# A change to a kernel

A Trainium2 kernel in raw Bass. Each change is traced through the code before it is run; then its result is given, and at the end why.

## The inputs

From the reference program:

~~~python
kernel_name = 'mk_xattn_ffn_d1_seqx_r8_02c0a2'
~~~

The reference program's inputs, by name, type and shape:

~~~text
x: float32 [4, 256, 128]
ctx_512: float32 [4, 64, 64]
L0_xattn_Wk: float32 [128, 128]
L0_xattn_bk: float32 [128]
L0_xattn_Wq: float32 [128, 128]
L0_xattn_bq: float32 [128]
L0_xattn_Wv: float32 [128, 128]
L0_xattn_bv: float32 [128]
L0_xattn_Wck: float32 [64, 128]
L0_xattn_bck: float32 [128]
L0_xattn_Wcq: float32 [128, 128]
L0_xattn_bcq: float32 [128]
L0_xattn_Wcv: float32 [64, 128]
L0_xattn_bcv: float32 [128]
L0_xattn_Wp: float32 [128, 128]
L0_xattn_bp: float32 [128]
L0_ffn_Wr: float32 [128, 32]
L0_ffn_br: float32 [32]
L0_ffn_Wg_s: float32 [128, 64]
L0_ffn_bg_s: float32 [64]
L0_ffn_Wu_s: float32 [128, 64]
L0_ffn_bu_s: float32 [64]
L0_ffn_Wd_s: float32 [64, 128]
L0_ffn_bd_s: float32 [128]
L0_ffn_Wg: float32 [32, 128, 64]
L0_ffn_bg: float32 [32, 64]
L0_ffn_Wu: float32 [32, 128, 64]
L0_ffn_bu: float32 [32, 64]
L0_ffn_Wd: float32 [32, 64, 128]
L0_ffn_bd: float32 [32, 128]
~~~

## The kernel

This version passes the check below. Parts that the changes do not touch are left out, as marked.

~~~python
from contextlib import ExitStack
import concourse.bass as bass
from concourse import mybir
F32 = mybir.dt.float32
F32R = mybir.dt.float32r
BF16 = mybir.dt.bfloat16
ACT = mybir.ActivationFunctionType
ALU = mybir.AluOpType
AX = mybir.AxisListType
P = 128
BATCH, SEQ, C = 4, 256, 128
CTX, CTX_C = 64, 64
HEADS, D = 16, 8
GROUP = 4
GROUPS = HEADS // GROUP
STEPS = BATCH * GROUPS
TOKENS = BATCH * SEQ
CTX_KEYS = BATCH * CTX
TILES = TOKENS // P
CHUNK = 512
CHUNKS = TOKENS // CHUNK
PARTS = 3
QUERY_PARTS, KEY_PARTS = (0, 1, 0), (0, 0, 1)
NORM_GROUPS = ((0, 2), (2, 4), (4, 8))
SHIFT_ROW = PARTS * GROUP * D
ROWS = SHIFT_ROW + GROUP
PART = GROUP * D
RING = 4
EXPERTS, TOP, INNER = 32, 8, 64
SPREADS = 4
SPREAD_UNITS = 4
PAIRS = EXPERTS // 2
UNITS = PAIRS + 1
SHARED = PAIRS
SCALE = float(1.0 / D ** 0.5)
LN_EPS = 1e-5
MASKED = -1e30
BIAS_GATE, BIAS_UP = 0, UNITS
BIAS_Q, BIAS_K, BIAS_CQ, BIAS_CK = range(2 * UNITS, 2 * UNITS + 4)
BIAS_ROWS = 2 * UNITS + 4
ORDER = ((1, BIAS_K), (0, BIAS_Q), (2, BIAS_CQ))
LEAD = 6
LAST = 4
WORK = ([(u, c) for c in range(CHUNKS) for u in range(LEAD)]
        + [(u, c) for u in range(LEAD, UNITS - LAST) for c in range(CHUNKS)]
        + [(u, c) for c in range(CHUNKS) for u in range(UNITS - LAST, UNITS)])
ITEMS = len(WORK)
assert WORK[-1][0] == SHARED
SLOTS = 6
ROUND_STEP = STEPS - SLOTS
LAST_USE = {u: max(n for n, e in enumerate(WORK) if e[0] == u) for u in range(UNITS)}
FIRST_USE = {u: min(n for n, e in enumerate(WORK) if e[0] == u) for u in range(UNITS)}
SPLIT_AT = {LAST_USE[u - SLOTS] + 4: u for u in range(SLOTS, UNITS)}
CHUNK_DONE = [max(n for n, e in enumerate(WORK) if e[1] == c) for c in range(CHUNKS)]
assert all(n < FIRST_USE[u] for n, u in SPLIT_AT.items()) and len(SPLIT_AT) == UNITS - SLOTS
B_NAT0, B_NATC, B_NAT1, B_ST, B_OUT, B_MISC = 0, 1, 2, 4, 6, 7
B_GATE, B_UP, B_WIDE = 0, 2, 4
B_QKC, B_VALUE, B_BIAS, B_CK = 4, 7, 2, 3
B_CV = B_OUT
FIRST_BATCHES = 2
def build(nc, x, ctx, w, out):
    with ExitStack() as stack:
        def sb(name, shape, dt=F32, until=None):
            return (until or stack).enter_context(nc.sbuf_tensor(name, shape, dt))
        def sem(name):
            return stack.enter_context(nc.semaphore(name))
        psum = stack.enter_context(nc.psum_tensor("psum", [P, 8, CHUNK], F32))
# ... lines 68 to 124 left out
        with ExitStack() as attention:
# ... lines 126 to 130 left out
            key_blocks = sb("key_blocks", [P, RING, GROUP, SEQ], F32R, until=attention)
            ckey_blocks = sb("ckey_blocks", [P, GROUPS, BATCH, GROUP, CTX], F32R, until=attention)
            ckey_rows = sb("ckey_rows", [P, GROUPS, CTX_KEYS], F32R, until=attention)
            spread_f = sb("spread_f", [P, SPREAD_UNITS, P], until=attention)
# ... lines 135 to 144 left out
        in_k_bias = sem("in_k_bias")
        in_ctx = sem("in_ctx")
        in_w_ck = sem("in_w_ck")
        in_w_cv = sem("in_w_cv")
        in_w_kq = sem("in_w_kq")
        in_w_cqv = sem("in_w_cqv")
        in_w_p = sem("in_w_p")
        in_wide = sem("in_wide")
        in_bp = sem("in_bp")
        in_router = sem("in_router")
        in_down_bias = sem("in_down_bias")
        in_ffn = [sem(f"in_ffn{k}") for k in range(SLOTS)]
        placed_k = [[sem(f"placed_k{k}_{g}") for g in range(GROUPS)] for k in range(2)]
        pool_placed_k = {g: sem(f"pool_placed_k{g}") for g in range(1, GROUPS)}
        placed_q = [[sem(f"placed_q{k}_{g}") for g in range(GROUPS)] for k in range(2)]
        placed_ck = [sem(f"placed_ck{g}") for g in range(GROUPS)]
        stored = sem("stored")
        have_mask = sem("have_mask")
        rows_set = sem("rows_set")
        bias_rows_set = sem("bias_rows_set")
        b_down_set = sem("b_down_set")
        pool_ckey_blocks_set = sem("pool_ckey_blocks_set")
        ckey_rows_set = sem("ckey_rows_set")
        zeroed = sem("zeroed")
        have_ident = sem("have_ident")
        have_causal = sem("have_causal")
        have_spread = sem("have_spread")
        g_chain = sem("g_chain")
        have_rstd = sem("have_rstd")
        have_x_bp = sem("have_x_bp")
        selected = sem("selected")
        y_added = sem("y_added")
        ffn_lo = sem("ffn_lo")
        pool_lo_done = sem("pool_lo_done")
        v_chain = sem("v_chain")
        var_ready = sem("var_ready")
        x_normed = sem("x_normed")
        have_idents = sem("have_idents")
        w_qkv_split = sem("w_qkv_split")
        have_bias_cols = sem("have_bias_cols")
        have_ffn_bias = sem("have_ffn_bias")
        have_ctxT = sem("have_ctxT")
        ck_split = sem("ck_split")
# ... lines 188 to 193 left out
        v_ckey_blocks_set = sem("v_ckey_blocks_set")
        a_ckey_blocks_set = sem("a_ckey_blocks_set")
        fill_set = sem("fill_set")
        have_neg_mean = sem("have_neg_mean")
# ... lines 198 to 224 left out
        exp_done = sem("exp_done")
# ... lines 226 to 259 left out
        def row(v):
            return v.rearrange("(o n) -> o n", o=1)
        def bank(n, cols=CHUNK):
            return psum[:, n, 0:cols]
        def tokens(b, tile=None):
            lo = b * SEQ + (tile or 0) * P
            return slice(lo, lo + (SEQ if tile is None else P))
        TAIL = ("y_turn", "project", "x2_turn", "router")
# ... lines 268 to 297 left out
        LAST_ITEM = ITEMS - 1
        POOL_LO = [*range(8), LAST_ITEM - 2]
        VECTOR_LO = [n for n in range(LAST_ITEM) if n not in POOL_LO]
        def projected(b, n, half):
            if n == 0:
                return keys[:, half, tokens(b)]
            return queries[:, half, b, n - 1, :]
        def product_bank(b, n):
            if b < FIRST_BATCHES:
                return bank(B_QKC + n, SEQ)
            half = n % 2
            return psum[:, B_MISC, SEQ * half:SEQ * (half + 1)]
        def value_bank(b):
            half = b >= FIRST_BATCHES
            return psum[:, B_VALUE, SEQ * half:SEQ * (half + 1)]
        def lo_done(n):
            if n in POOL_LO:
                return pool_lo_done, POOL_LO.index(n) + 1
            return hid_lo_done, VECTOR_LO.index(n) + 1
        def routed(n):
            return sum(u != SHARED for u, _ in WORK[:n])
        def rows_of(n):
            return slice(INNER if WORK[n][0] == SHARED else 0, P)
        HALF = CHUNK // 2
        HALVES = (slice(0, HALF), slice(HALF, CHUNK))
        block = stack.enter_context(nc.Block())
        def rows_of_part(part):
            return slice(part, SHIFT_ROW, PARTS)
        def keys_of(b, g):
            if b == 0 and g:
                return pool_placed_k[g], 48
            return placed_k[b % 2][g], 48 * (b // 2 + (b % 2 == 1 or g == 0))
        def place_keys(eng, b, g, parts=range(PARTS)):
            mine = slice(PART * g, PART * (g + 1))
            for part in parts:
                half = KEY_PARTS[part]
                eng.dma_start(key_rows[rows_of_part(part), b % 2, g, :].bitcast(F32),
                              keys[mine, half, tokens(b)].bitcast(F32)).then_inc(keys_of(b, g)[0], 16)
        def place_queries(eng, b, g, parts=range(PARTS)):
            mine = slice(PART * g, PART * (g + 1))
            for part in parts:
                half = QUERY_PARTS[part]
                eng.dma_start(query_rows[rows_of_part(part), b % 2, g, :, :].bitcast(F32),
                              queries[mine, half, b, :, :].bitcast(F32)).then_inc(placed_q[b % 2][g], 16)
        def place_ctx_keys(eng, g):
            for part, half in enumerate(KEY_PARTS):
                eng.dma_start(ckey_rows[rows_of_part(part), g, :].bitcast(F32),
                              ckeys[PART * g:PART * (g + 1), half, :].bitcast(F32)).then_inc(placed_ck[g], 16)
        def key_block(i, j):
            b, g = divmod(i, GROUPS)
            return (key_blocks[0:ROWS, i % RING, j, :], key_rows[0:ROWS, b % 2, g, :].bitcast(F32),
                    head_mask[0:ROWS, j:j + 1])
        def ckey_block(g, j):
            return (ckey_blocks[0:ROWS, g, :, j, :],
                    ckey_rows[0:ROWS, g, :].rearrange("p (b k) -> p b k", b=BATCH).bitcast(F32),
                    head_mask[0:ROWS, j:j + 1])
# ... lines 354 to 382 left out
        def _(sp):
            def load_x(k):
                lo, hi = NORM_GROUPS[k]
                sp.dma_start(x_sb[:, lo:hi, :], x_t[:, lo:hi, :]).then_inc(in_x[k], 16)
# ... lines 387 to 396 left out
            for n, name in enumerate(("bv", "bcv")):
                sp.dma_start(b_wide[:, n, :], row(w[name]).to_broadcast([P, C])).then_inc(in_wide, 16)
            sp.wait_ge(bias_rows_set, 1)
            for name, r0 in (("bg", BIAS_GATE), ("bu", BIAS_UP)):
# ... lines 401 to 419 left out
            sp.dma_start(b_down[2 * EXPERTS:2 * EXPERTS + 1, :], row(w["bd_s"])).then_inc(in_down_bias, 16)
            sp.dma_start(b_wide[:, 2, :], row(w["bp"]).to_broadcast([P, C])).then_inc(in_bp, 16)
            sp.dma_start(b_r[:, :], row(w["br"]).to_broadcast([P, EXPERTS])).then_inc(in_router, 16)
            place_batch(sp, 2)
            for u in range(SLOTS // 2):
# ... lines 425 to 433 left out
        def _(pool):
            chained = [0]
            def chain(ins):
                chained[0] += 1
                ins.then_inc(g_chain, 1)
                pool.wait_ge(g_chain, chained[0])
# ... lines 440 to 446 left out
            def first_rstd(k):
                lo, hi = NORM_GROUPS[k]
                pool.wait_ge(var_ready, k + 1)
                pool.tensor_tensor(rstd[:, lo:hi], var_eps[:, lo:hi], minus_half[:, 0:hi - lo],
                                   ALU.pow).then_inc(have_rstd, 1)
# ... lines 452 to 455 left out
            pool.wait_ge(x_normed, NORM_GROUPS[0][1])
            pool.memset(value[:, :, :, D:D + 1], 1.0).then_inc(zeroed, 1)
            pool.memset(ckey_rows[:, :, :].bitcast(F32), -1.0).then_inc(ckey_rows_set, 1)
            chain(pool.memset(cvalue[:, :, :, :], 0.0))
            first_rstd(1)
            pool.wait_ge(ck_rounded, 1)
            pool.wait_ge(ck_split, 1)
            pool.wait_ge(ckey_rows_set, 1)
            place_ctx_keys(pool, 0)
            pool.wait_ge(qkc_rounded, 1)
            pool.wait_ge(qkc_split, 1)
            place_keys(pool, 0, 1)
            first_rstd(2)
            place_ctx_keys(pool, 1)
            place_keys(pool, 0, 2)
            pool.wait_ge(have_rstd, 3)
            pool.memset(cvalue[0:CTX, :, :, D:D + 1], 1.0).then_inc(zeroed, 1)
            pool.wait_ge(zeroed, 2)
            pool.memset(cvalue[CTX:P, :, :, 32 + D:32 + D + 1], 1.0).then_inc(zeroed, 1)
            place_ctx_keys(pool, 2)
            place_keys(pool, 0, 3)
            place_ctx_keys(pool, 3)
            def expand_ctx(g):
                pool.wait_ge(placed_ck[g], 48)
                for j in range(GROUP):
                    blocks, rows, mine = ckey_block(g, j)
                    pool.tensor_tensor(blocks, rows, mine.unsqueeze(2).to_broadcast([ROWS, BATCH, CTX]),
                                       ALU.mult).then_inc(pool_ckey_blocks_set, 1)
            pool.wait_ge(have_mask, 1)
            pool.wait_ge(zeroed, 3)
            expand_ctx(2)
            pool.wait_ge(pool_ckey_blocks_set, GROUP)
            def add_bp(b):
                for t in (2 * b, 2 * b + 1):
                    ins = pool.tensor_tensor(x_sb[:, t, :], x_sb[:, t, :], b_wide[:, 2, :], ALU.add)
                ins.then_inc(have_x_bp, 1)
            def make_spread(k):
                if k:
                    pool.wait_ge(spread_copied, k)
                body = spread_f[:, :, :].rearrange("p u (e i) -> p u e i", e=2)
                chain(pool.memset(spread_f[:, :, :], 0.0))
                for half in range(2):
                    ins = pool.affine_select(out=body, in_=body, compare_op=ALU.not_equal, fill=1.0,
                                             base=-EXPERTS * half - 2 * SPREAD_UNITS * k,
                                             pattern=[[-2, SPREAD_UNITS], [-1, 2], [0, INNER]],
                                             channel_multiplier=1)
                    if half == 0:
                        chain(ins)
                ins.then_inc(have_spread, 1)
            def split_unit(u):
                k = u % SLOTS
                pool.wait_ge(ffn_rounded, u + 1)
                ins = pool.tensor_tensor(w_ffn_lo[:, k, :, :], w_ffn[:, k, :, :], w_ffn_hi[:, k, :, :].bitcast(F32),
                                         ALU.subtract).then_inc(ffn_lo, 1)
            def add_y(i):
                b, g = divmod(i, GROUPS)
                pool.wait_ge(normalized, i + 1)
                if g == 0 and b >= 2:
                    pool.wait_ge(t_y, b - 1)
                pool.tensor_tensor(y_nat[:, b % 2, :, PART * g:PART * (g + 1)],
                                   o_norm[:, i % 2, 0:2 * PART].rearrange("p (t c) -> p t c", t=2),
                                   o_norm[:, i % 2, 2 * PART:4 * PART].rearrange("p (t c) -> p t c", t=2),
                                   ALU.add).then_inc(y_added, 1)
            def tail(name, b):
                if name == "project":
                    pool.wait_ge(var2_ready, b + 1)
                    pool.tensor_tensor(rstd[:, 2 * b:2 * b + 2], var_eps[:, 2 * b:2 * b + 2], minus_half[:, 0:2],
                                       ALU.pow).then_inc(have_rstd, 1)
            for i in range(STEPS):
                pool.wait_ge(exp_done, 4 * i + 2)
                for_k0 = probs[:, i % 2, 0:2, :].rearrange("p c (j q) -> p (c j) q", j=2)[:, :, 0:P]
                pool.affine_select(out=for_k0, in_=for_k0, compare_op=ALU.is_ge, fill=0.0, base=0,
                                   pattern=[[0, GROUP], [1, P]], channel_multiplier=-1).then_inc(selected, 1)
                pool.wait_ge(exp_done, 4 * i + 3)
                for_k1 = probs[:, i % 2, 2, :].rearrange("p (j q) -> p j q", j=GROUP)
                pool.affine_select(out=for_k1, in_=for_k1, compare_op=ALU.is_ge, fill=0.0, base=0,
                                   pattern=[[0, GROUP], [1, P]], channel_multiplier=-1).then_inc(selected, 1)
                if i >= 2:
                    add_y(i - 2)
                for name, b in tail_at.get(i, ()):
                    tail(name, b)
                if i == 0:
                    pool.wait_ge(selected, 2)
                    expand_ctx(3)
                    pool.wait_ge(pool_ckey_blocks_set, 2 * GROUP)
                    chain(pool.memset(route[:, :, :, :], 0.0))
                    pool.memset(route[:, :, :, 2 * EXPERTS:2 * EXPERTS + 1], 1.0).then_inc(zeroed, 1)
                if i in (3, 5, 7, 9):
                    if i == 3:
                        pool.wait_ge(in_bp, 16)
                        pool.wait_ge(x_normed, TILES)
                    add_bp(i // 2 - 1)
                if i < BATCH:
                    pass
                elif i % 2 and i // 2 - 2 < SPREADS:
                    make_spread(i // 2 - 2)
                if ROUND_STEP <= i < ROUND_STEP + SLOTS:
                    split_unit(i - ROUND_STEP)
            add_y(STEPS - 2)
            add_y(STEPS - 1)
            def lower_half(n):
                pool.wait_ge(hid_rounded, n + 1)
                if n >= 3:
                    pool.wait_ge(m_down, n - 2)
                pool.tensor_tensor(hid_lo[:, n % 3, :], hid[:, n % 3, :], hid_hi[:, n % 3, :].bitcast(F32),
                                   ALU.subtract).then_inc(pool_lo_done, 1)
            for n in POOL_LO[:-1]:
                if ("project", BATCH - 1) in [beside.get((n, slot)) for slot in "ABC"]:
                    tail("project", BATCH - 1)
                lower_half(n)
            for u in range(SLOTS, UNITS):
                split_unit(u)
            lower_half(POOL_LO[-1])
        @block.scalar
        def _(act):
            act.dma_start(ctx_sb[:, :, :], ctx.rearrange("(h a) k c -> (a k) h c", a=2)).then_inc(in_ctx, 16)
            act.dma_start(w_ctx[:, 0, :], w["Wck"]).then_inc(in_w_ck, 16)
            for name, r0 in (("bq", BIAS_Q), ("bcq", BIAS_CQ)):
                act.dma_start(qkc_bias[r0 - BIAS_Q:r0 - BIAS_Q + 1, :], row(w[name])).then_inc(in_q_bias, 16)
            def expand(i):
                b, g = divmod(i, GROUPS)
                if i == 0:
                    act.wait_ge(have_mask, 1)
                act.wait_ge(*keys_of(b, g))
                if i >= RING:
                    act.wait_ge(m_st, 4 * (i - RING) + 4)
                for j in (2, 3):
                    blocks, rows, mine = key_block(i, j)
                    act.activation(blocks, rows, ACT.Identity, scale=mine).then_inc(a_blocks_set, 1)
            def expand_ctx(g):
                act.wait_ge(placed_ck[g], 48)
                for j in (2, 3):
                    blocks, rows, mine = ckey_block(g, j)
                    act.activation(blocks, rows, ACT.Identity, scale=mine).then_inc(a_ckey_blocks_set, 1)
            def copy_hi(dst, src, done):
                act.copy(dst, src).then_inc(done, 1)
            act.wait_ge(t_ctx, 1)
            act.copy(ctxT[:, :, 1, :], psum[0:CTX_C, B_VALUE, 0:CTX_KEYS]
                     .rearrange("p (b k) -> p b k", b=BATCH)).then_inc(have_ctxT2, 1)
            act.wait_ge(in_w_kq, 32)
            for n in (1, 0):
                ins = act.copy(w_qkv_hi[:, n, :], w_qkv[:, n, :])
            ins.then_inc(w_qkv_rounded, 1)
            def round_x(b):
                act.wait_ge(t_x, b + 1)
                copy_hi(xT_hi[:, tokens(b)], bank(b % 2, SEQ), xT_rounded)
            def round_qkc(b, n):
                bias = ORDER[n][1]
                act.wait_ge(m_qkc, 3 * b + max(n, b >= FIRST_BATCHES) + 1)
                act.activation(projected(b, n, 0), product_bank(b, n), ACT.Identity,
                               bias=bias_cols[:, bias:bias + 1]).then_inc(qkc_rounded, 1)
            round_x(0)
            for b in range(FIRST_BATCHES):
# ... lines 609 to 617 left out
                if b == 0:
# ... lines 619 to 622 left out
                    expand(0)
                    expand_ctx(0)
                    expand(1)
            def shift(i):
                b, g = divmod(i, GROUPS)
                act.wait_ge(t_max, i + 1)
                act.copy(query_rows[SHIFT_ROW:ROWS, b % 2, g, :, :],
                         psum[0:GROUP, B_MISC, :].rearrange("p (s n) -> p s n", s=2)).then_inc(shift_placed, 1)
            def exps(i, parts):
                if i >= 2:
                    act.wait_ge(m_out, i - 1)
                for c in parts:
                    act.wait_ge(m_st, 4 * i + c + 1)
                    act.activation(probs[:, i % 2, c, :], bank(B_ST + c % 2), ACT.Exp,
                                   scale=SCALE).then_inc(exp_done, 1)
            def copy_out(i):
                act.wait_ge(m_out, i + 1)
                if i >= 2:
                    act.wait_ge(t_out, i - 1)
                act.copy(o_sb[:, i % 2, :], bank(B_OUT)).then_inc(o_copied, 1)
            def round_unit(u):
                k = u % SLOTS
                act.wait_ge(in_ffn[k], 48 * (u // SLOTS + 1))
                if u >= SLOTS:
                    act.wait_ge(m_down, LAST_USE[u - SLOTS] + 1)
                act.copy(w_ffn_hi[:, k, :, :], w_ffn[:, k, :, :]).then_inc(ffn_rounded, 1)
            def tail(name, b):
                if name == "x_pair":
                    act.wait_ge(t_x, b + 1)
                    copy_hi(xT_hi[:, CHUNK:TOKENS], bank(B_MISC), xT_rounded)
                if name == "keys_queries":
                    round_qkc(b, 0)
                    round_qkc(b, 1)
                if name == "cross_values":
                    act.wait_ge(m_v, b + 1)
                    round_qkc(b, 2)
                if name == "y_turn":
                    act.wait_ge(t_y, b + 1)
                    copy_hi(yT_hi[:, :], bank(B_MISC, SEQ), yT_rounded)
                if name == "x2_turn":
                    act.wait_ge(t_x2, b + 1)
                    copy_hi(xT_hi[:, tokens(b)], bank(B_MISC, SEQ), x2T_rounded)
                if name == "route_turn":
                    act.wait_ge(t_route, b + 1)
                    act.copy(routeT[:, tokens(b)], bank(B_MISC, SEQ)).then_inc(routeT_ready, 1)
            def tail_rest(name, b):
                if name == "router":
                    act.wait_ge(logits_ready, b + 1)
                    act.activation(exp_neg[:, :, :], logits[:, :, :], ACT.Exp, scale=-1.0).then_inc(exp_neg_ready, 1)
            def norm(t):
                act.activation(x1[:, t, :], x_sb[:, t, :], ACT.Identity, scale=rstd[:, t:t + 1],
                               bias=neg_mean[:, t:t + 1]).then_inc(x_normed, 1)
            shift(0)
            expand_ctx(1)
            expand(2)
            for i in range(STEPS):
                exps(i, (0,))
                if i == 0:
                    act.wait_ge(have_neg_mean, 1)
                    for t in range(*NORM_GROUPS[2]):
                        norm(t)
                if i + 1 < STEPS:
                    shift(i + 1)
                exps(i, (1,))
                if i + 3 < STEPS:
                    expand(i + 3)
                if i == 6:
                    act.wait_ge(in_w_p, 16)
                    act.copy(w_qkv_hi[:, 4, :], w_qkv[:, 4, :]).then_inc(w_qkv_rounded, 1)
                    act.wait_ge(in_router, 32)
                    copy_hi(w_r_hi[:, :], w_r[:, :], w_r_rounded)
                    act.wait_ge(in_down_bias, 48)
                    copy_hi(b_down_hi[:, :], b_down[:, :], b_down_rounded)
                if ROUND_STEP <= i < ROUND_STEP + SLOTS:
                    round_unit(i - ROUND_STEP)
                if i % 2 and 0 <= i // 2 - 3 < SPREADS:
                    k = i // 2 - 3
                    act.wait_ge(have_spread, k + 1)
                    act.copy(spread[:, SPREAD_UNITS * k:SPREAD_UNITS * (k + 1), :],
                             spread_f[:, :, :]).then_inc(spread_copied, 1)
                exps(i, (2, 3))
                for name, b in tail_at.get(i, ()):
                    tail(name, b)
# ... lines 706 to 711 left out
            def left_over(n, slot):
                name, b = beside.get((n, slot), ("", 0))
                if name == "attend":
                    copy_out(b)
                tail(name, b)
                name, b = v_beside.get((n, slot), ("", 0))
                if name == "router":
                    tail_rest(name, b)
# ... lines 720 to 724 left out
            for g in range(GROUPS):
                act.wait_ge(placed_ck[g], 48)
            for g in range(1, GROUPS):
                act.wait_ge(pool_placed_k[g], 48)
# ... lines 729 to 766 left out
        def _(dve):
            chained = [0]
            def chain(ins):
                chained[0] += 1
                ins.then_inc(v_chain, 1)
                dve.wait_ge(v_chain, chained[0])
            def norm_stats(src, tiles, done):
                for k in range(tiles.start, tiles.stop):
                    ins = dve.bn_stats(stats[:, k, :], src[:, k, :])
                chain(ins)
                for k in range(tiles.start, tiles.stop):
                    ins = dve.bn_aggr(moments[:, k, :], stats[:, k, :])
                chain(ins)
                dve.tensor_scalar(var_eps[:, tiles], moments[:, tiles, 1], LN_EPS, None, ALU.add).then_inc(done, 1)
            def lo_half(dst, src, hi, done):
                return dve.tensor_tensor(dst, src, hi.bitcast(F32), ALU.subtract).then_inc(done, 1)
            def stats_of(k):
                dve.wait_ge(in_x[k], 16)
                norm_stats(x_sb, slice(*NORM_GROUPS[k]), var_ready)
            def norm(k):
                dve.wait_ge(have_rstd, k + 1)
                for t in range(*NORM_GROUPS[k]):
                    dve.tensor_scalar(x1[:, t, :], x_sb[:, t, :], moments[:, t, 0:1], rstd[:, t:t + 1],
                                      ALU.subtract, ALU.mult).then_inc(x_normed, 1)
            def expand(i):
                b, g = divmod(i, GROUPS)
                dve.wait_ge(*keys_of(b, g))
                if i >= RING:
                    dve.wait_ge(m_st, 4 * (i - RING) + 4)
                for j in (0, 1):
                    blocks, rows, mine = key_block(i, j)
                    dve.tensor_scalar(blocks, rows, mine, None, ALU.mult).then_inc(v_blocks_set, 1)
            def expand_ctx(g):
                dve.wait_ge(placed_ck[g], 48)
                for j in (0, 1):
                    blocks, rows, mine = ckey_block(g, j)
                    dve.tensor_scalar(blocks, rows, mine, None, ALU.mult).then_inc(v_ckey_blocks_set, 1)
            def lo_weights(n):
                return dve.tensor_tensor(w_qkv_lo[:, n, :], w_qkv[:, n, :], w_qkv_hi[:, n, :].bitcast(F32),
                                         ALU.subtract)
# ... lines 807 to 810 left out
            chain(dve.tensor_reduce(head_mask[:, :], ident[:, 0:SHIFT_ROW].rearrange("p (j r) -> p j r", j=GROUP),
                                    AX.X, ALU.add))
            dve.tensor_tensor(head_mask[:, :], head_mask[:, :], ident[:, SHIFT_ROW:ROWS], ALU.add).then_inc(have_mask, 1)
            dve.wait_ge(have_ctxT2, 1)
            dve.tensor_copy(ctxT[:, :, 0, :],
# ... lines 816 to 820 left out
            def value_add(dst, src, which, done):
                dve.tensor_tensor(dst, src, which, ALU.add).then_inc(done, 1)
            def split_x(b):
                dve.wait_ge(xT_rounded, b + 1)
                lo_half(xT_lo[:, tokens(b)], bank(b % 2, SEQ), xT_hi[:, tokens(b)], xT_split)
            def split_qkc(b, n):
                bias = ORDER[n][1]
                dve.wait_ge(qkc_rounded, 3 * b + max(n, b >= FIRST_BATCHES) + 1)
                dve.scalar_tensor_tensor(out=projected(b, n, 1), in0=product_bank(b, n),
                                         scalar=bias_cols[:, bias:bias + 1],
                                         in1=projected(b, n, 0).bitcast(F32),
                                         op0=ALU.add, op1=ALU.subtract).then_inc(qkc_split, 1)
            def values(b):
                dve.wait_ge(m_v, b + 1)
                if b == 0:
                    dve.wait_ge(in_wide, 32)
                    dve.wait_ge(zeroed, 1)
                value_add(value[:, 2 * b:2 * b + 2, :, 0:D],
                          value_bank(b).rearrange("p (t h d) -> p t h d", t=2, h=HEADS),
                          b_wide[:, 0, :].rearrange("p (h d) -> p h d", h=HEADS).unsqueeze(1)
                          .to_broadcast([P, 2, HEADS, D]), have_value)
# ... lines 842 to 862 left out
            def cvalues():
                dve.wait_ge(m_cv, 1)
                dve.wait_ge(zeroed, 3)
                for h in range(2):
                    rows = slice(CTX * h, CTX * (h + 1))
                    src = psum[rows, B_CV, :].rearrange("p (b q e d) -> p b q e d", b=BATCH, e=2, d=D)[:, :, :, h, :]
                    wide = b_wide[rows, 1, :].rearrange("p (q e d) -> p q e d", e=2, d=D)[:, :, h, :]
                    value_add(cvalue[rows, :, :, 32 * h:32 * h + D], src,
                              wide.unsqueeze(1).to_broadcast([CTX, BATCH, HEADS // 2, D]), have_cvalue)
            def maxima(i, outputs=-1):
# ... lines 873 to 875 left out
                def tile_0():
                    dve.tensor_reduce(to[:, 0, :], bank(B_NAT0).rearrange("p (j k) -> p j k", j=GROUP),
                                      AX.X, ALU.max).then_inc(max_done, 1)
                def tile_1():
                    dve.tensor_reduce(to[:, 1, :],
                                      psum[:, B_NAT1:B_NAT1 + 2, :].rearrange("p k (j c) -> p j k c", j=GROUP),
                                      AX.XY, ALU.max).then_inc(max_done, 1)
                def context():
                    dve.tensor_reduce(to[:, 2:4, :],
                                      bank(B_NATC).rearrange("p (t j k) -> p t j k", t=2, j=GROUP),
                                      AX.X, ALU.max).then_inc(max_done, 1)
                dve.wait_ge(m_nat, 3 * i + 1)
                tile_0()
# ... lines 889 to 903 left out
            def normalize(i):
                turned = bank(B_MISC).rearrange("p (j d) -> p j d", d=32)
                dve.wait_ge(t_out, i + 1)
                chain(dve.reciprocal(r_den[:, :].unsqueeze(2), turned[:, :, D:D + 1]))
                if i >= 2:
                    dve.wait_ge(y_added, i - 1)
                dve.tensor_tensor(o_norm[:, i % 2, :].rearrange("p (j d) -> p j d", d=D), turned[:, :, 0:D],
                                  r_den[:, :].unsqueeze(2).to_broadcast([P, 16, D]), ALU.mult)\
                   .then_inc(normalized, 1)
            def tail(name, b):
                mine = slice(2 * b, 2 * b + 2)
                if name == "x_pair":
                    dve.wait_ge(xT_rounded, b + 1)
                    lo_half(xT_lo[:, CHUNK:TOKENS], bank(B_MISC), xT_hi[:, CHUNK:TOKENS], xT_split)
                if name == "keys_queries":
                    split_qkc(b, 0)
                    split_qkc(b, 1)
                if name == "cross_values":
                    split_qkc(b, 2)
                    values(b)
                if name == "y_turn":
                    dve.wait_ge(yT_rounded, b + 1)
                    lo_half(yT_lo[:, :], bank(B_MISC, SEQ), yT_hi[:, :], yT_split)
                if name == "project":
                    dve.wait_ge(m_proj, b + 1)
                    dve.wait_ge(have_x_bp, b + 1)
                    dve.tensor_tensor(x1[:, mine, :], bank(B_MISC, SEQ).rearrange("p (t c) -> p t c", t=2),
                                      x_sb[:, mine, :], ALU.add).then_inc(x1_ready, 1)
                if name == "x2_turn":
                    dve.wait_ge(x2T_rounded, b + 1)
                    lo_half(xT_lo[:, tokens(b)], bank(B_MISC, SEQ), xT_hi[:, tokens(b)],
                            x2T_split)
                if name == "router":
                    dve.wait_ge(m_router, b + 1)
                    dve.tensor_tensor(logits[:, :, :], bank(B_MISC, 2 * EXPERTS).rearrange("p (t e) -> p t e", t=2),
                                      b_r[:, :].unsqueeze(1).to_broadcast([P, 2, EXPERTS]),
                                      ALU.add).then_inc(logits_ready, 1)
# ... lines 941 to 954 left out
            def long_part(name, b):
                mine = slice(2 * b, 2 * b + 2)
                if name == "norm":
                    dve.wait_ge(have_rstd, len(NORM_GROUPS) + b + 1)
                    for t in range(2):
                        k = 2 * b + t
                        dve.tensor_scalar(x2_norm[:, t, :], x1[:, k, :], moments[:, k, 0:1], rstd[:, k:k + 1],
                                          ALU.subtract, ALU.mult).then_inc(x2_normed, 1)
                if name == "weights":
                    chain(dve.tensor_reduce(top_sum[:, :], top[:, :, :], AX.X, ALU.add))
# ... lines 965 to 972 left out
                    if b == 0:
                        dve.wait_ge(zeroed, 4)
                    to = route[:, b % 2, :, :]
                    chain(dve.tensor_copy(to[:, :, 0:EXPERTS].bitcast(F32R), affinity[:, :, :]))
# ... lines 977 to 979 left out
            dve.tensor_copy(bias_cols[:, 0:2 * UNITS],
                            psum[:, B_BIAS, GROUP:GROUP + 2 * UNITS]).then_inc(have_ffn_bias, 1)
            dve.wait_ge(have_mask, 1)
            expand(0)
            expand_ctx(0)
# ... lines 985 to 989 left out
            dve.scalar_tensor_tensor(out=neg_mean[:, rest], in0=moments[:, rest, 0], scalar=-1.0, in1=rstd[:, rest],
                                     op0=ALU.mult, op1=ALU.mult).then_inc(have_neg_mean, 1)
            expand(1)
            expand_ctx(1)
# ... lines 994 to 1020 left out
            def residual(c, part, turned, done):
                first = (CHUNK * c + part.start) // P
                tiles = slice(first, first + (part.stop - part.start) // P)
                dve.wait_ge(t_ffn, done)
                dve.tensor_tensor(result[:, tiles, :], turned.rearrange("p (t h) -> p t h", h=C),
                                  x1[:, tiles, :], ALU.add).then_inc(result_ready, 1)
            def left_over(n, slot):
                name, b = v_beside.get((n, slot), ("", 0))
                if name == "norm":
                    long_part(name, b)
                name, b = beside.get((n, slot), ("", 0))
                if name == "turn_out":
                    normalize(b)
                tail(name, b)
                name, b = v_beside.get((n, slot), ("", 0))
                if name == "weights":
                    long_part(name, b)
                tail_rest(name, b)
            def lower_half(n):
                dve.wait_ge(hid_rounded, n + 1)
                dve.wait_ge(m_down, n - 2)
                k, rows = n % 3, rows_of(n)
                lo_half(hid_lo[rows, k, :], hid[rows, k, :], hid_hi[rows, k, :], hid_lo_done)
            for n in range(ITEMS):
# ... lines 1045 to 1048 left out
                if u != SHARED:
                    dve.wait_ge(m_up, routed(n + 1))
                    dve.wait_ge(gate_done, n + 1)
                    dve.scalar_tensor_tensor(out=gated[:, n % 3, :], in0=bank(B_UP + n % 2),
                                             scalar=bias_cols[:, BIAS_UP + u:BIAS_UP + u + 1],
                                             in1=gate[:, n % 3, :], op0=ALU.add, op1=ALU.mult).then_inc(gated_done, 1)
                if n:
                    left_over(n, "B")
# ... lines 1057 to 1061 left out
                if u != SHARED:
                    dve.wait_ge(m_wide, routed(n + 1))
                    dve.wait_ge(gated_done, routed(n + 1))
                    dve.tensor_tensor(hid[:, n % 3, :], gated[:, n % 3, :], bank(B_WIDE + n % 2),
                                      ALU.mult).then_inc(hid_done, 1)
                else:
                    for h, part in enumerate((slice(0, CHUNK),) if n < LAST_ITEM else HALVES):
# ... lines 1069 to 1085 left out
        def turn_ffn(pe, part, to, nth):
            pe.wait_ge(ffnT_copied, nth)
            for k in range((part.stop - part.start) // P):
                ins = pe.transpose(to[:, P * k:P * (k + 1)], ffnT[:, part.start + P * k:part.start + P * (k + 1)],
                                   ident[:, :])
            ins.then_inc(t_ffn, 1)
        @block.tensor
        def _(pe):
            misc_read = []
            def take_misc(reader, count):
                if misc_read:
                    pe.wait_ge(*misc_read.pop())
                if reader:
                    misc_read.append((reader, count))
            def product3(dst, w_hi, w_lo, x_hi, x_lo, start=True, stop=True):
                pe.matmul(dst, w_hi, x_hi, start=start, stop=False, skip_group_check=True)
                pe.matmul(dst, w_hi, x_lo, start=False, stop=False, skip_group_check=True)
                return pe.matmul(dst, w_lo, x_hi, start=False, stop=stop, skip_group_check=True)
            def turn_x(b):
                if b >= 2:
                    pe.wait_ge(xT_split, b - 1)
                for k in range(2):
                    pe.wait_ge(x_normed, 2 * b + k + 1)
                    ins = pe.transpose(psum[:, b % 2, P * k:P * (k + 1)], x1[:, 2 * b + k, :], ident[:, :])
                ins.then_inc(t_x, 1)
# ... lines 1111 to 1125 left out
            def project_qkc(b, n):
                tensor = ORDER[n][0]
                product3(product_bank(b, n), w_qkv_hi[:, tensor, :], w_qkv_lo[:, tensor, :],
                         xT_hi[:, tokens(b)], xT_lo[:, tokens(b)]).then_inc(m_qkc, 1)
            def project_values(b):
                for k in range(2):
                    t = tokens(b, k)
                    ins = product3(value_bank(b)[:, P * k:P * (k + 1)], xT_hi[:, t], xT_lo[:, t], w_qkv_hi[:, 3, :],
                                   w_qkv_lo[:, 3, :])
                ins.then_inc(m_v, 1)
            def run_idle(count, to):
                for _ in range(count):
                    pe.matmul(bank(to), fill[:, 0:P], fill[:, :], start=True, stop=True, skip_group_check=True)
# ... lines 1139 to 1163 left out
            def context_values():
                pe.wait_ge(in_w_cv, 16)
                for b in range(BATCH):
                    ins = pe.matmul(psum[:, B_CV, C * b:C * (b + 1)], ctxT[:, b, :, :], w_ctx[:, 1, :], start=True,
                                    stop=True)
                ins.then_inc(m_cv, 1)
            def natural(i):
                b, g = divmod(i, GROUPS)
                KR = SHIFT_ROW
# ... lines 1173 to 1177 left out
                    pe.wait_ge(have_idents, 1)
                pe.wait_ge(v_blocks_set, 2 * i + 2)
                pe.wait_ge(a_blocks_set, 2 * i + 2)
                pe.wait_ge(placed_q[b % 2][g], 48 * (b // 2 + 1))
                blocks = key_blocks[0:KR, i % RING, :, :]
                def masked(to, q, k):
                    diagonal = q == k
                    if diagonal:
                        pe.matmul(to, ident_bf[:, :], causal[:, :, :], start=True, stop=False, skip_group_check=True)
                    return pe.matmul(to, query_rows[0:KR, b % 2, g, 0, P * q:P * (q + 1)],
                                     blocks[:, :, P * k:P * (k + 1)],
                                     start=not diagonal, stop=True, skip_group_check=True)
                def tile_1():
                    masked(bank(B_NAT1), 1, 0)
                    masked(bank(B_NAT1 + 1), 1, 1).then_inc(m_nat, 1)
                masked(bank(B_NAT0), 0, 0).then_inc(m_nat, 1)
                if i == 0:
                    pe.wait_ge(have_ffn_bias, 1)
                    tile_1()
                if b == 0 and g < 2:
                    pe.wait_ge(v_ckey_blocks_set, 2 * g + 2)
                    pe.wait_ge(a_ckey_blocks_set, 2 * g + 2)
                if b == 0 and g >= 2:
                    pe.wait_ge(pool_ckey_blocks_set, GROUP * (g - 1))
                for t in range(2):
                    ins = pe.matmul(psum[:, B_NATC, SEQ * t:SEQ * (t + 1)],
                                    query_rows[0:KR, b % 2, g, 1, P * t:P * (t + 1)],
                                    ckey_blocks[0:KR, g, b, :, :], start=True, stop=True)
                ins.then_inc(m_nat, 1)
                if i:
                    tile_1()
            def turn_max(i):
                if i == 0:
                    pe.wait_ge(have_value, FIRST_BATCHES)
                take_misc(shift_placed, i + 1)
                if i < 4:
                    run_idle(2, B_MISC)
                pe.wait_ge(max_done, 3 * i + 3)
                for n in range(4):
                    ins = pe.matmul(psum[0:GROUP, B_MISC, P * n:P * (n + 1)], row_max[:, i % 2, n, :],
                                    ident_r[:, :], start=True, stop=True)
                ins.then_inc(t_max, 1)
            def scores(i, c):
                b, g = divmod(i, GROUPS)
                if c == 0:
# ... lines 1223 to 1226 left out
                if c < 2:
                    for j in range(2):
                        ins = pe.matmul(psum[:, to, SEQ * j:SEQ * (j + 1)],
                                        key_blocks[0:ROWS, i % RING, 2 * c + j, 0:P],
                                        query_rows[0:ROWS, b % 2, g, 0, :], start=True, stop=True)
                if c == 2:
                    for j in range(GROUP):
                        ins = pe.matmul(psum[:, to, P * j:P * (j + 1)], key_blocks[0:ROWS, i % RING, j, P:SEQ],
                                        query_rows[0:ROWS, b % 2, g, 0, P:SEQ], start=True, stop=True)
                if c == 3:
                    for j in range(2):
                        ins = pe.matmul(psum[:, to, SEQ * j:SEQ * (j + 1)],
                                        ckey_blocks[0:ROWS, g, b, 2 * j:2 * j + 2, :].rearrange("p j k -> p (j k)"),
                                        query_rows[0:ROWS, b % 2, g, 1, :], start=True, stop=True)
                ins.then_inc(m_st, 1)
            def attend_self(i):
# ... lines 1243 to 1247 left out
                pe.wait_ge(have_value, b + 1)
                pe.wait_ge(selected, 2 * i + 1)
                for j in range(GROUP):
                    pe.matmul(psum[32 * j:32 * j + D + 1, B_OUT, 0:SEQ], value[:, 2 * b, GROUP * g + j, :],
                              probs[:, i % 2, j // 2, SEQ * (j % 2):SEQ * (j % 2 + 1)], start=True, stop=False,
                              skip_group_check=True)
                pe.wait_ge(selected, 2 * i + 2)
                for j in range(GROUP):
                    pe.matmul(psum[32 * j:32 * j + D + 1, B_OUT, P:SEQ], value[:, 2 * b + 1, GROUP * g + j, :],
                              probs[:, i % 2, 2, P * j:P * (j + 1)], start=False, stop=True, skip_group_check=True)
            def attend_context(i):
                b, g = divmod(i, GROUPS)
                pe.wait_ge(exp_done, 4 * i + 4)
                for j in range(2):
                    ins = pe.matmul(psum[64 * j:64 * j + 32 + D + 1, B_OUT, SEQ:2 * SEQ],
                                    cvalue[:, b, 2 * g + j, :], probs[:, i % 2, 3, SEQ * j:SEQ * (j + 1)],
                                    start=False, stop=True, skip_group_check=True)
                ins.then_inc(m_out, 1)
            def turn_out(i):
                pe.wait_ge(o_copied, i + 1)
                take_misc(normalized, i + 1)
                for n in range(4):
                    ins = pe.transpose(psum[:, B_MISC, P * n:P * (n + 1)], o_sb[:, i % 2, P * n:P * (n + 1)],
                                       ident[:, :])
                ins.then_inc(t_out, 1)
            def tail(name, b):
                reader = {"x_pair": xT_split, "keys_queries": qkc_split, "cross_values": have_value, "y_turn": yT_split, "project": x1_ready,
                          "x2_turn": x2T_split, "router": logits_ready,
                          "route_turn": routeT_ready}[name]
                take_misc(reader, 3 * b + 2 if name == "keys_queries" else b + 1)
                if name == "x_pair":
                    pe.wait_ge(x_normed, TILES)
                    for k in range(2 * b, TILES):
                        ins = pe.transpose(psum[:, B_MISC, P * (k % 4):P * (k % 4 + 1)], x1[:, k, :], ident[:, :])
                    ins.then_inc(t_x, 1)
                if name == "keys_queries":
                    pe.wait_ge(xT_split, FIRST_BATCHES + 1)
                    project_qkc(b, 0)
                    project_qkc(b, 1)
                if name == "cross_values":
                    project_qkc(b, 2)
                    project_values(b)
                if name == "y_turn":
                    pe.wait_ge(y_added, 4 * b + 4)
                    for t in range(2):
                        ins = pe.transpose(psum[:, B_MISC, P * t:P * (t + 1)], y_nat[:, b % 2, t, :], ident[:, :])
                    ins.then_inc(t_y, 1)
                if name == "project":
                    pe.wait_ge(yT_split, b + 1)
                    pe.wait_ge(w_qkv_split, 3)
                    for t in range(2):
                        mine = slice(P * t, P * (t + 1))
                        ins = product3(psum[:, B_MISC, mine], yT_hi[:, mine], yT_lo[:, mine], w_qkv_hi[:, 4, :],
                                       w_qkv_lo[:, 4, :])
                    ins.then_inc(m_proj, 1)
                if name == "x2_turn":
                    pe.wait_ge(x2_normed, 2 * b + 2)
                    for t in range(2):
                        ins = pe.transpose(psum[:, B_MISC, P * t:P * (t + 1)], x2_norm[:, t, :], ident[:, :])
                    ins.then_inc(t_x2, 1)
                if name == "router":
                    pe.wait_ge(x2T_split, b + 1)
                    pe.wait_ge(w_r_split, 1)
                    for t in range(2):
                        ins = product3(psum[:, B_MISC, EXPERTS * t:EXPERTS * (t + 1)], xT_hi[:, tokens(b, t)],
                                       xT_lo[:, tokens(b, t)], w_r_hi[:, :], w_r_lo[:, :])
                    ins.then_inc(m_router, 1)
                if name == "route_turn":
                    pe.wait_ge(route_ready, b + 1)
                    for t in range(2):
                        ins = pe.transpose(psum[:, B_MISC, P * t:P * (t + 1)], route[:, b % 2, t, :], ident[:, :])
                    ins.then_inc(t_route, 1)
# ... lines 1320 to 1351 left out
            def left_over(n, slot):
                name, b = beside.get((n, slot), ("", 0))
                if name == "attend":
                    attend_self(b)
                    attend_context(b)
                elif name == "turn_out":
                    turn_out(b)
                elif name:
                    tail(name, b)
# ... lines 1361 to 1374 left out
            for n in range(ITEMS + 2):
# ... lines 1376 to 1397 left out
                if n >= 2:
# ... lines 1399 to 1409 left out
                    if m < LAST_ITEM:
                        pe.wait_ge(*lo_done(m))
                        product3(y, w_ffn_hi[rows, k, 2, :], w_ffn_lo[rows, k, 2, :], hid_hi[rows, m % 3, :],
                                 hid_lo[rows, m % 3, :], start=False, stop=u == UNITS - 1).then_inc(m_down, 1)
                    else:
                        for h, part in enumerate(HALVES):
# ... lines 1416 to 1424 left out
NAMES = {
# ... lines 1426 to 1428 left out
def kernel(**inputs):
# ... lines 1430 to 1434 left out
    def declare(name):
        a = np.ascontiguousarray(inputs[name])
        arrays[f"in_{name}"] = a
        return nc.dram_tensor(f"in_{name}", a.shape, mybir.dt.from_np(a.dtype), kind="ExternalInput").ap()
# ... lines 1439 to 1441 left out
    out = nc.dram_tensor("out_x", (BATCH, SEQ, C), F32, kind="ExternalOutput").ap()
# ... lines 1443 to 1446 left out
~~~

## The check

Each version is built for the chip and then run in the instruction-level simulator with its race detector on. The run must end, and the outputs must be finite and agree with the reference within bounds. A version can fail by a data race, a semaphore race, a deadlock, NaN or inf, wrong values, a read of memory that it has not written, or a refusal by the build. The simulator fills memory that was never written with NaN and refuses most reads of bytes that still belong to an earlier tile. The race detector takes semaphore waits and drains, with what follows from them, as order. Queue order serves between TensorE's matmuls and transposes, except in the row-tile case below; on another engine it does not order a compute instruction's write after an earlier compute instruction's read, whatever the distance. It also counts as data races, when nothing orders them, two engines on one PSUM bank and 32-partition quadrant, reads included; two matmuls from different row tiles of one tiling mode into one bank and quadrant; and two Pool instructions in which different Q7 cores both read or both write the same 16 partitions, the cores being counted from each operand's start partition. A wait on an engine's compute instruction covers its earlier compute instructions. Most reads of SBUF or PSUM bytes last written under another tensor's name are refused, padding included.

## Change 1, to the kernel above

~~~diff
--- before.py
+++ after.py
@@ -163,7 +163,6 @@
         rows_set = sem("rows_set")
         bias_rows_set = sem("bias_rows_set")
         b_down_set = sem("b_down_set")
-        pool_ckey_blocks_set = sem("pool_ckey_blocks_set")
         ckey_rows_set = sem("ckey_rows_set")
         zeroed = sem("zeroed")
         have_ident = sem("have_ident")
@@ -475,16 +474,7 @@
             place_ctx_keys(pool, 2)
             place_keys(pool, 0, 3)
             place_ctx_keys(pool, 3)
-            def expand_ctx(g):
-                pool.wait_ge(placed_ck[g], 48)
-                for j in range(GROUP):
-                    blocks, rows, mine = ckey_block(g, j)
-                    pool.tensor_tensor(blocks, rows, mine.unsqueeze(2).to_broadcast([ROWS, BATCH, CTX]),
-                                       ALU.mult).then_inc(pool_ckey_blocks_set, 1)
-            pool.wait_ge(have_mask, 1)
             pool.wait_ge(zeroed, 3)
-            expand_ctx(2)
-            pool.wait_ge(pool_ckey_blocks_set, GROUP)
             def add_bp(b):
                 for t in (2 * b, 2 * b + 1):
                     ins = pool.tensor_tensor(x_sb[:, t, :], x_sb[:, t, :], b_wide[:, 2, :], ALU.add)
@@ -535,9 +525,6 @@
                 for name, b in tail_at.get(i, ()):
                     tail(name, b)
                 if i == 0:
-                    pool.wait_ge(selected, 2)
-                    expand_ctx(3)
-                    pool.wait_ge(pool_ckey_blocks_set, 2 * GROUP)
                     chain(pool.memset(route[:, :, :, :], 0.0))
                     pool.memset(route[:, :, :, 2 * EXPERTS:2 * EXPERTS + 1], 1.0).then_inc(zeroed, 1)
                 if i in (3, 5, 7, 9):
@@ -582,9 +569,9 @@
                 for j in (2, 3):
                     blocks, rows, mine = key_block(i, j)
                     act.activation(blocks, rows, ACT.Identity, scale=mine).then_inc(a_blocks_set, 1)
-            def expand_ctx(g):
+            def expand_ctx(g, heads=(2, 3)):
                 act.wait_ge(placed_ck[g], 48)
-                for j in (2, 3):
+                for j in heads:
                     blocks, rows, mine = ckey_block(g, j)
                     act.activation(blocks, rows, ACT.Identity, scale=mine).then_inc(a_ckey_blocks_set, 1)
             def copy_hi(dst, src, done):
@@ -681,6 +668,8 @@
                     act.wait_ge(have_neg_mean, 1)
                     for t in range(*NORM_GROUPS[2]):
                         norm(t)
+                if i < 2:
+                    expand_ctx(i + 2, range(GROUP))
                 if i + 1 < STEPS:
                     shift(i + 1)
                 exps(i, (1,))
@@ -1196,9 +1185,8 @@
                     tile_1()
                 if b == 0 and g < 2:
                     pe.wait_ge(v_ckey_blocks_set, 2 * g + 2)
-                    pe.wait_ge(a_ckey_blocks_set, 2 * g + 2)
-                if b == 0 and g >= 2:
-                    pe.wait_ge(pool_ckey_blocks_set, GROUP * (g - 1))
+                if b == 0:
+                    pe.wait_ge(a_ckey_blocks_set, 2 * g + 2 + 2 * max(g - 1, 0))
                 for t in range(2):
                     ins = pe.matmul(psum[:, B_NATC, SEQ * t:SEQ * (t + 1)],
                                     query_rows[0:KR, b % 2, g, 1, P * t:P * (t + 1)],
~~~

### Trace

1. The hunks, in order.
 - (a) The semaphore `pool_ckey_blocks_set` is no longer declared.
 - (b) Pool loses its `expand_ctx`, the wait on `have_mask`, `expand_ctx(2)` and the wait on its result. It keeps `pool.wait_ge(zeroed, 3)`.
 - (c) At `i == 0` Pool loses `pool.wait_ge(selected, 2)`, `expand_ctx(3)` and its wait. The `route` memsets stay.
 - (d) ScalarE's `expand_ctx` takes `heads`, default (2, 3).
 - (e) ScalarE calls `expand_ctx(i + 2, range(GROUP))` at i = 0 and 1, between `exps(i, (0,))` and `shift(i + 1)`.
 - (f) `natural` waits for `a_ckey_blocks_set` at `2 * g + 2 + 2 * max(g - 1, 0)` when b is 0. VectorE's wait stays for g < 2.

2. Hunk (a): the printed uses of the name are Pool's increments and waits and the wait in `natural`, all removed. The left-out parts of `natural` and others might name it, but no printed line shows that. Nothing further rests on them.

3. Do the counts of (f) match the increments? ScalarE's program order is `expand_ctx(0)`: 2 increments, total 2. Then `expand_ctx(1)`: total 4. Then group 2 with four heads: total 8. Then group 3: total 12. The thresholds are g=0: 2; g=1: 4+0 = 4; g=2: 6+2 = 8; g=3: 8+4 = 12. Each equals the total after its own group. One engine makes all the increments, and ScalarE's queue is strict FIFO by the Trainium skill's "PSUM — Partial Sum Buffer", so no other group's increment can meet a threshold early.

4. Are all bytes of `ckey_blocks` written before TensorE reads them? Groups 0 and 1: VectorE writes heads 0 and 1 (`for j in (0, 1)`), ScalarE heads 2 and 3, and both waits remain. Groups 2 and 3: ScalarE writes heads 0 to 3 on rows 0:100. `natural` reads rows 0:96 for `ckey_blocks[0:KR, g, b, :, :]`, and context scores read 0:100. Every `BATCH` slot is in the output `ckey_blocks[0:ROWS, g, :, j, :]`, so b = 1 to 3 are written as well. Scores of the same i come after that i's `natural`, since the maxima and the shift lie between them. No unwritten byte is left.

5. Is the new operand legal on ScalarE? Output is SBUF F32R, input is SBUF viewed as F32, [100, 4, 64], and scale is `head_mask[0:ROWS, j:j + 1]`. These are the forms already used for j = 2, 3; heads 0 and 1 shift only a free offset. The Trainium skill's "ScalarE: Activation LUTs" allows a per-partition pointer scale. The value is a row times 0 or 1, as Pool's multiply gave, and the output dtype is unchanged. Values agree.

6. What orders ScalarE's reads of `ckey_rows[.., 2..3, ..]`? Rows 0:96 come from three DMAs, each adding 16 to `placed_ck[g]`; ScalarE waits for 48, the full count. Rows 96:100 come from Pool's memset to -1.0. Pool waits on `ckey_rows_set` before `place_ctx_keys(pool, 0)`, hence before all later ones, so `placed_ck[g]` at 48 implies the memset. `head_mask` is covered by `act.wait_ge(have_mask, 1)` in `expand(0)`, earlier on ScalarE. So Pool's removed `have_mask` wait had only Pool's own mask reads to protect, and those are gone.

7. Can ScalarE stand still in trip 0? It finishes `exps(0, (0,))`, waits `have_neg_mean`, norms tiles 4 to 7, then waits `placed_ck[2]`. Pool issues those three DMAs after `first_rstd(2)`, `have_rstd` 3, and `zeroed` 2. `have_neg_mean` already needs the rstd values that Pool made. None of those Pool waits asks for ScalarE's expansion or for `shift(1)`. `placed_ck[3]` is issued before `pool.wait_ge(zeroed, 3)`, ahead of Pool's main loop, so trip 1's wait ends as well.

8. Can TensorE's wait close a cycle? `natural(2)` needs total 8, made after `exps(0, (0,))`, which needs `scores(0, 0)`. `natural(3)` needs 12, made after `exps(1, (0,))`, which needs `scores(1, 0)`. A cycle needs `natural(2)` issued ahead of `scores(0, 0)`, or `natural(3)` ahead of `scores(1, 0)`. TensorE's step loop lies in left-out lines, so its exact place is not shown. What is printed: `shift(i + 1)` needs `natural(i + 1)` and its maxima, and the expansions stand before it. `natural(i)` also needs `a_blocks_set` 2i+2, and `expand(3)` follows `exps(0, (1,))`; lookaheads of one or two fit that ScalarE order. With either lookahead, placed after the first scores of its trip, each wait is satisfiable. A residue of risk remains here, and no printed line makes a cycle.

9. Hunk (c): does the loss of `selected` 2 expose a Pool pair? The neighbours are now two `affine_select` on `probs` slot 0 and a memset of `route`. The memory differs, and all operands start at partition 0, so each Q7 core keeps its own 16 partitions. The two `route` memsets still have `chain` between them. TensorE waits on `selected` itself before reading `probs`. When slot 0 is rewritten at i = 2, ScalarE waits `m_out` 1, which follows TensorE's waits for `selected` 1 and 2.

10. Hunk (b): the last early Pool write is `cvalue[CTX:P, ...]`, starting at partition 64, where core 0 would write partitions that core 4 owns in a zero-based operand. The kept `zeroed` 3 wait separates it from the next Pool compute instruction. Before it, `zeroed` 2 separates the other `cvalue` memset and `chain` the zeroing. The pair stays ordered.

11. Reuse after attention: ScalarE's reads of `ckey_rows` and writes of `ckey_blocks` for g = 2, 3 come before the increments TensorE waits on, and a wait on an engine's compute instruction covers its earlier compute instructions. TensorE's later `m_st` and `m_out` therefore carry them, as they carry groups 0 and 1. Between ScalarE's own instructions the new writes touch neither `query_rows`, `probs` nor PSUM, so `shift` and `exps` meet no new overlap.

12. Weighing: counts, coverage, legality and input order all close. The riskiest new access is TensorE's read of groups 2 and 3, closed by `pe.wait_ge(a_ckey_blocks_set, 2 * g + 2 + 2 * max(g - 1, 0))` at 8 and 12. The only open place is TensorE's unseen issue order, where a deadlock is possible but not indicated. The forecast is a pass.

Verdict before the run: it passes the check (chance of passing: 88 in 100).

### Result

The version passed the check. It also gave the right result on a Trainium2 chip.

## Why change 1 passed

A near version failed with a data race:

~~~text
RaceCondition: Serialization hazard (Pool instruction with Q7 core 0 writing SBUF partitions 64-79 then Pool instruction with Q7 core 4 writing SBUF partitions 64-79): the earlier instruction is Pool instruction #33 and engine Pool is only synchronized with Pool instructions through #32 when the current instruction issues; two Q7 cores both reading, or both writing, the same 16 SBUF partitions at the same time can corrupt data and hang the Pool engine (seen on trn2 hardware). Make the Pool engine wait for the earlier instruction's completion before it issues the current one.
Earlier instruction:
[cut]
~~~

From that version to this one:

~~~diff
--- before.py
+++ after.py
@@ -475,4 +475,5 @@
             place_keys(pool, 0, 3)
             place_ctx_keys(pool, 3)
+            pool.wait_ge(zeroed, 3)
             def add_bp(b):
                 for t in (2 * b, 2 * b + 1):
@@ -525,5 +526,4 @@
                     tail(name, b)
                 if i == 0:
-                    pool.wait_ge(zeroed, 3)
                     chain(pool.memset(route[:, :, :, :], 0.0))
                     pool.memset(route[:, :, :, 2 * EXPERTS:2 * EXPERTS + 1], 1.0).then_inc(zeroed, 1)
~~~

The change could most easily break at a seam in Pool's program that it leaves standing. `pool.memset(cvalue[CTX:P, :, :, 32 + D:32 + D + 1], 1.0)` starts at partition 64, so Q7 core 0 writes partitions 64-79. With `expand_ctx(2)` gone, the next Pool compute instruction is the first `affine_select` on `probs` at i = 0. It starts at partition 0, so core 4 writes partitions 64-79. The kept `pool.wait_ge(zeroed, 3)` ahead of the loop covers the memset's own increment, the third on `zeroed`.

The near version has that wait only inside `if i == 0:`, after both `affine_select` calls. Its message names core 0 and then core 4 writing 64-79, and says that Pool is synchronized only through #32 when #33 is the earlier instruction. The message names no buffers, so the pair is likely this memset and the first `affine_select`. The deciding rule comes from the message and the stated check: different buffers do not help, because the 16 partitions are what counts. In the kernel before the change the same wait stood before `expand_ctx(2)`.

The moved expansion also holds: ScalarE's totals 2, 4, 8, 12 equal `natural`'s thresholds.

The trace in hindsight. The forecast was right, and step 10 decided it: it saw that core 0 writes "partitions that core 4 owns in a zero-based operand" and closed this with the kept `zeroed` 3 wait. The near version's message bears that out.

Recounted: `zeroed` reaches 1, 2, 3 in program order, and ScalarE's totals 2, 4, 8, 12 match the waits.

Step 12 ranked TensorE's read as the riskiest access, although the evidence puts the narrow margin at step 10. Step 8 rested on TensorE's left-out step loop; the pass settles that no deadlock follows in the simulator, and the chip run also ended correctly. Step 2's doubt about hidden uses of the removed name is settled by the build.

To carry over. When Pool work is removed, find the new next Pool compute instruction after one starting at another partition, count the Q7 cores from each operand's start, and check that the wait on the earlier one stands before it, even when the buffers differ.
